# A change to a kernel

A Trainium2 kernel in raw Bass. Each change is traced through the code before it is run; then its result is given, and at the end why.

## The inputs

From the reference program:

~~~python
kernel_name = 'mk_conv_attn_hybrid_d2_conv_nchw256_r2_79b051'
~~~

The reference program's inputs, by name, type and shape:

~~~text
x: float32 [16, 128, 32, 32]
L0_conv_dw0_w: float32 [128, 1, 3, 3]
L0_conv_dw0_bn: float32 [4, 128]
L0_conv_ffn0_w1: float32 [256, 128]
L0_conv_ffn0_bn1: float32 [4, 256]
L0_conv_ffn0_w2: float32 [128, 256]
L0_conv_ffn0_bn2: float32 [4, 128]
L0_conv_qkv_w: float32 [4, 64, 32]
L0_conv_qkv_bn: float32 [4, 4, 64]
L0_conv_qdw_w: float32 [64, 1, 5, 5]
L0_conv_qdw_bn: float32 [4, 64]
L0_conv_attn_bias: float32 [4, 49]
L0_conv_proj_w: float32 [128, 128]
L0_conv_proj_bn: float32 [4, 128]
L0_conv_dw1_w: float32 [128, 1, 3, 3]
L0_conv_dw1_bn: float32 [4, 128]
L0_conv_ffn1_w1: float32 [256, 128]
L0_conv_ffn1_bn1: float32 [4, 256]
L0_conv_ffn1_w2: float32 [128, 256]
L0_conv_ffn1_bn2: float32 [4, 128]
L1_attn_ln_gamma: float32 [128]
L1_attn_ln_beta: float32 [128]
L1_attn_Wq: float32 [128, 128]
L1_attn_bq: float32 [128]
L1_attn_Wk: float32 [128, 128]
L1_attn_bk: float32 [128]
L1_attn_Wv: float32 [128, 128]
L1_attn_bv: float32 [128]
L1_attn_Wpos: float32 [128, 128]
L1_attn_u_bias: float32 [4, 32]
L1_attn_v_bias: float32 [4, 32]
L1_attn_Wout: float32 [128, 128]
L1_attn_bout: float32 [128]
L1_ffn_Wg: float32 [128, 8]
L1_ffn_bg: float32 [8]
L1_ffn_W1: float32 [8, 128, 512]
L1_ffn_b1: float32 [8, 512]
L1_ffn_W2: float32 [8, 512, 128]
L1_ffn_b2: float32 [8, 128]
~~~

## The kernel

This version passes the check below. Parts that the changes do not touch are left out, as marked.

~~~python
from contextlib import ExitStack
import numpy as np
import concourse.bass as bass
from concourse import mybir
F32 = mybir.dt.float32
F32R = mybir.dt.float32r
ALU = mybir.AluOpType
ACT = mybir.ActivationFunctionType
AX = mybir.AxisListType
C = 128
T = 1024
P = 128
TT = T // P
HALF = 512
# ... lines 15 to 17 left out
class Chain:
    def __init__(self, sem, per):
        self.sem, self.per = sem, per
    def begin(self, eng, n):
        self.eng, self.base, self.k = eng, n * self.per, 0
    def step(self, instruction):
        instruction.then_inc(self.sem, 1)
        self.k += 1
        self.eng.wait_ge(self.sem, self.base + self.k)
    def end(self):
        assert self.k == self.per, (self.k, self.per)
# ... lines 29 to 36 left out
def moe_phase(nc, NB, x_dram, out_dram, wg, bg, w1, b1, w2, b2, ident_dram, lower_dram):
# ... lines 38 to 43 left out
    with ExitStack() as ctx:
        def sb(name, shape, dt=F32):
            return ctx.enter_context(nc.sbuf_tensor("moe_" + name, shape, dt))
        def sem(name):
            return ctx.enter_context(nc.semaphore("moe_" + name))
        def psum(name, shape):
            return ctx.enter_context(nc.psum_tensor("moe_" + name, shape, F32))
        ident = sb("ident", [P, P])
# ... lines 52 to 105 left out
        norm_chain = Chain(sem("norm_step"), 3)
        gate_chain = Chain(sem("gate_step"), 9)
# ... lines 108 to 130 left out
        def _(sp):
            sp.dma_start(ident[:], ident_dram).then_inc(weights_loaded, 16)
# ... lines 133 to 190 left out
        def _(act):
# ... lines 192 to 211 left out
            def weigh(n, k, first):
                act.wait_ge(diff_ready, n + 1)
                act.activation(flat(gate[:]), flat(diff[:]), ACT.Exp).then_inc(exp_ready, 1)
# ... lines 215 to 217 left out
        def _(dve):
# ... lines 219 to 235 left out
            def variance(n, k, first):
# ... lines 237 to 239 left out
                dve.tensor_scalar(var[:], total[:], 1.0 / C, 1e-5, ALU.mult, ALU.add).then_inc(var_ready, 1)
            def normalise(n, k, first):
                dve.wait_ge(rstd_ready, n + 1)
                dve.wait_ge(centred, n + 1)
                dve.tensor_tensor(xc[:], xc[:], col_bcast(rstd[:], C), ALU.mult).then_inc(normed, 1)
# ... lines 245 to 279 left out
            def residual(n, k):
                dve.wait_ge(gate_spread[0], 16 * n + 16)
                for half in range(2):
                    part = slice(half * HALF, (half + 1) * HALF)
                    dve.wait_ge(out_done, GROUPS * n + half + 1)
                    dve.tensor_tensor(acc[k][:, part], out_ps[:, half, :], x[k][:, part], ALU.add).then_inc(out_used, 1)
            def add_group(n, k, q):
                e, half = divmod(q, 2)
                part = slice(half * HALF, (half + 1) * HALF)
# ... lines 289 to 295 left out
                dve.tensor_tensor(scaled[:], out_ps[:, half, :], gate_all[:, e, part], ALU.mult).then_inc(out_used, 1)
                dve.wait_ge(out_used, GROUPS * n + 2 + q + 1)
                dve.tensor_tensor(acc[k][:, part], acc[k][:, part], scaled[:], ALU.add).then_inc(summed, 1)
# ... lines 299 to 309 left out
        def _(pe):
            def turn_x(n, k, first):
# ... lines 312 to 314 left out
                for t in range(TT):
                    last = pe.transpose(turn[:, t * P:(t + 1) * P], x[k][:, t * P:(t + 1) * P], ident[:])
                last.then_inc(x_turned, 1)
            def turn_norm(n, k, first):
                pe.wait_ge(normed, n + 1)
                for t in range(TT):
                    last = pe.transpose(turn[:, t * P:(t + 1) * P], xc[:, t, :], ident[:])
                last.then_inc(norm_turned, 1)
            def logits(n, k, first):
# ... lines 324 to 327 left out
                for t in range(TT):
                    cols = slice(t * P, (t + 1) * P)
# ... lines 330 to 332 left out
            def turn_gates(n, k, first):
                pe.wait_ge(gates_ready, n + 1)
                for t in range(TT):
                    last = pe.transpose(turn[0:E, t * P:(t + 1) * P], logit[:, t, :], ident[:])
                last.then_inc(gates_turned, 1)
            def run(n, k, ahead):
                def biases():
                    pe.wait_ge(gateT_ready, n + 1)
                    for half in range(2):
                        part = slice(half * HALF, (half + 1) * HALF)
                        if not (isinstance(n, int) and n == 0):
                            pe.wait_ge(out_used, GROUPS * n + half - 1)
                        pe.matmul(out_ps[:, half, :], b2s[:], gateT[k][:, part], start=True, stop=True).then_inc(out_done, 1)
                def first_product(g):
                    e, half, m = g // (2 * MC), g // MC % 2, g % MC
                    part = slice(half * HALF, (half + 1) * HALF)
                    rows = slice(m * P, (m + 1) * P)
                    pe.wait_ge(gelu_done, CHUNKS * n + max(g - NH + 1, 0))
                    for j, (w, a) in enumerate(((w1h, xnh[k]), (w1l, xnh[k]), (w1h, xnl[k]))):
                        last = pe.matmul(hid_ps[:, g % NH, :], w[:, e, rows], a[:, part], start=(j == 0), stop=(j == 2))
# ... lines 353 to 376 left out
HEADS = 4
DH = C // HEADS
# ... lines 379 to 385 left out
def attention_phase(nc, NB, x_dram, y_dram, gamma, beta, w_qkv, bq, bk, bv, u_bias, v_bias, pos_stack, pos_t,
                    w_out, b_out, ident_dram, rot_dram, keys_dram, masks_dram, heads_dram):
    SCALE = 1.0 / float(np.sqrt(C))
    with ExitStack() as ctx:
        def sb(name, shape, dt=F32):
            return ctx.enter_context(nc.sbuf_tensor("att_" + name, shape, dt))
        def sem(name):
            return ctx.enter_context(nc.semaphore("att_" + name))
        def psum(name, shape):
            return ctx.enter_context(nc.psum_tensor("att_" + name, shape, F32))
        ident = sb("ident", [P, P])
# ... lines 397 to 452 left out
        norm_chain = Chain(sem("norm_step"), 3)
        turned_back = sem("turned_back")
        rot_chain = Chain(sem("rot_step"), 3)
        context_chain = Chain(sem("context_step"), 4)
        block = ctx.enter_context(nc.Block())
        before = {0: ["R0"], 1: ["R1"], 2: ["M1"], 3: ["M2"], 4: ["M3"], 5: ["M4"], 6: ["M6"], 7: ["X"]}
        after = {1: ["M0"], 5: ["M5"], 6: ["M7"]}
        image_items = {(0, 1): "V", (0, 3): "TX", (1, 0): "O", (1, 3): "TN", (2, 0): "Q", (2, 2): "K"}
        first_items = ["TX", "TN", "Q", "K", "R0", "R1"] + [f"M{i}" for i in range(TT)] + ["X"]
# ... lines 462 to 468 left out
        OF_NEXT_IMAGE = ("TX", "TN", "Q", "K")
        FIRST = len(first_items)
        def is_first(n):
            return isinstance(n, int) and n == 0
        def is_last(n):
            return isinstance(n, int) and n == NB - 1
        def number_of(n, name, h=None):
            ahead = order[:order.index((name, h))]
            if is_first(n):
# ... lines 478 to 481 left out
        def prepared_number(n, name):
            return first_items.index(name) if is_first(n) else number_of(n - 1, name)
        left_out = len(OF_NEXT_IMAGE) + 2 + TT + 1
        LAST_O = FIRST - 1 + len(order) * NB - left_out
        def image_loop(eng, prologue, step):
            for number, item in enumerate(first_items):
                prologue(item, number)
            def image(n):
                number = number_of(n, *order[0])
                for h in range(HEADS):
                    for i in range(STEPS):
                        placed = []
                        for names in (before[i], after.get(i, []) + ([image_items[h, i]] if (h, i) in image_items else [])):
                            numbered = []
                            for name in names:
# ... lines 497 to 499 left out
                                if is_first(n) and name == "O":
# ... lines 501 to 512 left out
        def _(sp):
            sp.dma_start(ident[:], ident_dram).then_inc(loaded, 16)
# ... lines 515 to 526 left out
            def load_stack(h):
                rows = slice(h * DH, (h + 1) * DH)
                for j, (a, b) in enumerate(((qh, kh), (ql, kh), (qh, kl))):
                    to = slice(j * DH, (j + 1) * DH)
                    sp.dma_start(raw(qs[to, h, :]), raw(a[rows, :])).then_inc(stack_loaded[h], 16)
                    sp.dma_start(raw(ks[to, h, :]), raw(b[rows, :])).then_inc(stack_loaded[h], 16)
# ... lines 533 to 537 left out
            def image(n):
# ... lines 539 to 541 left out
                if not is_first(n):
# ... lines 543 to 563 left out
        def _(pool):
# ... lines 565 to 583 left out
            def step(n, h, i, before, after):
# ... lines 585 to 588 left out
                pool.tensor_tensor(w[:, a:b], w[:, a:b], w[:, T:T + b - a], ALU.add).then_inc(band_step, 1)
                pool.wait_ge(band_step, J + 1)
                pool.tensor_tensor(w[:, a:b], w[:, a:b], w[:, T + b - a:T + 2 * (b - a)], ALU.add).then_inc(band_done, 1)
                if not (is_first(n) and h == 0 and i == 0):
# ... lines 593 to 598 left out
        def _(act):
# ... lines 600 to 602 left out
            def consume(item, number, image, head):
                if item in ("V", "TN", "Q", "K"):
# ... lines 605 to 609 left out
                elif item == "Q":
                    act.activation(qk[:], scratch[:, 0:T], ACT.Identity, bias=bias_q[:]).then_inc(scratch_read, 1)
                elif item == "K":
# ... lines 613 to 627 left out
            def take_sums(hh):
                act.wait_ge(sums_done, STEPS * hh + STEPS)
                if not is_first(hh):
# ... lines 631 to 633 left out
            def step(n, h, i, before, after):
                J = HEADS * STEPS * n + STEPS * h + i
                act.wait_ge(scores_done, J + 1)
                if not is_first(n) or STEPS * h + i >= 2:
# ... lines 638 to 640 left out
                act.activation(weights[i % 2][:, 0:width], score_ps[:, 0:width], ACT.Exp, scale=SCALE).then_inc(exps_done, 1)
                if not (is_first(n) and h == 0 and i == 0):
                    high_of(J - 1, i - 1, early=is_first(n) and h == 0 and i < 3)
                for item in before:
                    consume(*item)
                if i == 1 and not (is_first(n) and h == 0):
# ... lines 647 to 655 left out
        def _(dve):
            dve.wait_ge(loaded, 17 * 16)
            dve.tensor_copy(identr[:], ident[:])
# ... lines 659 to 665 left out
            low_rows = slice(2 * DH, 3 * DH)
# ... lines 667 to 675 left out
            dve.tensor_scalar(v_less_u[:], head_of[:], vec[:, 6:7], None, ALU.mult).then_inc(split_step, 1)
            dve.tensor_scalar(mask_u[:], head_of[:], vec[:, 5:6], None, ALU.mult).then_inc(split_step, 1)
            dve.wait_ge(split_step, 8)
            dve.tensor_tensor(v_less_u[:], v_less_u[:], mask_u[:], ALU.subtract).then_inc(setup_step, 1)
            dve.tensor_tensor(bias_q[:], vec[:, 2:3], vec[:, 5:6], ALU.add).then_inc(setup_step, 1)
            dve.wait_ge(setup_ps, 1)
            dve.tensor_copy(flat(pos_bias[:]), scratch[:, 0:2 * HEADS])
            dve.tensor_tensor(bias_out[:], scratch[:, 2 * HEADS:2 * HEADS + 1], vec[:, 7:8], ALU.add).then_inc(setup_step, 1)
            dve.wait_ge(setup_step, 5)
            def rotate(half, number, image, head):
                part = slice(half * HALF, (half + 1) * HALF)
                rot_chain.begin(dve, 2 * (HEADS * image + head) + half)
                dve.wait_ge(scratch_filled, number + 1)
                dve.scalar_tensor_tensor(turned[:, 0, :], scratch[:, 0:HALF], pos_bias[:, 0, head:head + 1], cos_t[:, part], ALU.add, ALU.mult)
                ins = dve.scalar_tensor_tensor(turned[:, 1, :], scratch[:, HALF:2 * HALF], pos_bias[:, 1, head:head + 1], sin_t[:, part], ALU.add, ALU.mult)
                ins.then_inc(scratch_read, 1)
                dve.wait_ge(scratch_read, number + 1)
                rot_chain.step(dve.tensor_tensor(rotated_f[:], turned[:, 0, :], turned[:, 1, :], ALU.add))
                rot_chain.step(dve.tensor_copy(rot_h[head % 2][:, part], rotated_f[:]))
                rot_chain.step(dve.tensor_tensor(rot_l[head % 2][:, part], rotated_f[:], raw(rot_h[head % 2][:, part]), ALU.subtract))
                rot_chain.end()
            def consume(item, number, image, head):
# ... lines 698 to 704 left out
                elif item == "TX":
                    norm_chain.begin(dve, image)
                    dve.wait_ge(scratch_filled, number + 1)
                    norm_chain.step(dve.tensor_reduce(total[:], scratch_tiles, AX.X, ALU.add))
                    norm_chain.step(dve.tensor_scalar(mean[:], total[:], 1.0 / C, None, ALU.mult))
# ... lines 710 to 716 left out
                elif item == "O":
                    dve.wait_ge(scratch_filled, number + 1)
                    dve.wait_ge(y_loaded, 16 * image + 16)
                    dve.scalar_tensor_tensor(y[:], scratch[:, 0:T], bias_out[:], y[:], ALU.add, ALU.add).then_inc(scratch_read, 1)
            def variance(n):
                dve.wait_ge(squared, n + 1)
                norm_chain.step(dve.tensor_reduce(total[:], sq[:], AX.X, ALU.add))
                norm_chain.end()
                dve.tensor_scalar(var[:], total[:], (1.0 + 1e-5) / C, 1e-10, ALU.mult, ALU.add).then_inc(var_ready, 1)
            def normalise(n):
                dve.wait_ge(rstd_ready, n + 1)
                dve.tensor_tensor(xc[:], xc[:], col_bcast(rstd[:], C), ALU.mult).then_inc(normed, 1)
# ... lines 729 to 733 left out
            def split_q(n):
                dve.wait_ge(scratch_read, prepared_number(n, "Q") + 1)
                if not is_first(n):
# ... lines 737 to 740 left out
            def split_k(n):
                dve.wait_ge(scratch_read, prepared_number(n, "K") + 1)
# ... lines 743 to 745 left out
            def divide_sums(hh, h, stage):
                low = slice(DH, 2 * DH)
                if stage == 0:
                    context_chain.begin(dve, hh)
# ... lines 750 to 755 left out
                elif stage == 2:
                    context_chain.step(dve.tensor_tensor(sums_rest[:], sums_rest[:], sums[0:DH, :], ALU.add))
                    context_chain.end()
                else:
                    dve.wait_ge(turned_back, hh + 1)
                    dve.tensor_tensor(context[h * DH:(h + 1) * DH, :], sums_rest[:], recip_all[:], ALU.mult).then_inc(context_ready, 1)
            def prologue(item, number):
# ... lines 763 to 768 left out
                elif item == "Q":
                    split_q(0)
                elif item == "K":
                    split_k(0)
            later = {(0, 5): variance, (0, 7): normalise, (1, 4): split_z, (2, 1): split_q, (2, 3): split_k}
            def step(n, h, i, before, after):
# ... lines 775 to 778 left out
                if 2 <= i < 6 and not (is_first(n) and h == 0):
# ... lines 780 to 787 left out
        def _(pe):
# ... lines 789 to 804 left out
            def by_bank(a, b):
                while a < b:
                    end = min(b, (a // HALF + 1) * HALF)
                    yield a, end
                    a = end
            def scores(h, i):
                keys = slice(i * P, (i + 1) * P)
# ... lines 812 to 816 left out
                stacked = ks[:, h, keys]
# ... lines 818 to 820 left out
                for kt, r in ((keys_h, rh), (keys_h, rl), (keys_l, rh)):
                    for c, d in by_bank(a, T):
                        products.append((c, d, kt[:, 0, keys], r[:, c:d]))
                    for c, d in by_bank(0, a):
                        products.append((c, d, kt[:, 1, keys], r[:, c + 1:d + 1]))
                    products.append((nxt, nxt + b - a, kt[:, 1, keys], r[:, a + 1:b + 1]))
# ... lines 827 to 830 left out
            def maxima(h, i):
                tile = slice(i * P, (i + 1) * P)
                after_tile = slice(i * P + 1, (i + 1) * P + 1)
# ... lines 834 to 848 left out
            def fill(item, number, image, head):
                pe.wait_ge(scratch_read, number)
                if item == "TX":
                    pe.wait_ge(x_loaded, 16 * image + 16)
                    for t in range(TT):
                        last = pe.transpose(scratch[:, t * P:(t + 1) * P], x[:, t * P:(t + 1) * P], ident[:])
                elif item == "TN":
                    pe.wait_ge(normed, image + 1)
                    for t in range(TT):
                        last = pe.transpose(scratch[:, t * P:(t + 1) * P], xc[:, t, :], ident[:])
                elif item in ("Q", "K"):
                    pe.wait_ge(z_low, image + 1)
                    w = 0 if item == "Q" else 1
# ... lines 862 to 866 left out
                elif item[0] == "R":
                    part = slice(int(item[1]) * HALF, (int(item[1]) + 1) * HALF)
                    pe.wait_ge(stack_loaded[head], 96 * (image + 1))
                    last = total_up(scratch, [(s * HALF, (s + 1) * HALF, posw[:, head, s, :], qs[0:3 * DH, head, part])
# ... lines 871 to 877 left out
                elif item == "X":
                    for t in range(TT):
                        last = pe.transpose(scratch[0:1, t * P:(t + 1) * P], neg_max[:, t:t + 1], ident[:])
# ... lines 881 to 885 left out
            def sum_values(n, h, i):
                J = HEADS * STEPS * n + STEPS * h + i
                pe.wait_ge(weights_ready, J + 1)
                if i == 0:
                    if h == 0:
                        pe.wait_ge(scratch_read, number_of(n, "V") + 1)
                    if not (is_first(n) and h == 0):
                        pe.wait_ge(sums_read, HEADS * n + h)
                both = vals[:, i, h, :, :].rearrange("p a d -> p (a d)")
                for part in (weights_h[i % 2], weights_l[i % 2]):
                    for c in (0, HALF):
                        last = pe.matmul(sum_ps[0:3 * DH, c:c + HALF], both, part[:, c:c + HALF],
                                         start=(i == 0 and part is weights_h[i % 2]), stop=(i == STEPS - 1 and part is weights_l[i % 2]))
                last.then_inc(sums_done, 1)
            def step(n, h, i, before, after):
                J = HEADS * STEPS * n + STEPS * h + i
                if not (is_first(n) and h == 0 and i == 0):
# ... lines 903 to 915 left out
                elif not is_first(n):
                    sum_values(n - 1, HEADS - 1, STEPS - 2 + i)
                for item in after:
                    fill(*item)
            image_loop(pe, lambda item, number: fill(item, number, 0, 0), step)
            for i in (STEPS - 2, STEPS - 1):
                sum_values(NB - 1, HEADS - 1, i)
            fill("O", LAST_O, NB - 1, 0)
SIDE = 32
WS = 7
NW = 5
WIN = WS * WS
WINDOWS = NW * NW
# ... lines 929 to 934 stand in the diff
AT_WINDOW_SCALE = 0.25
def conv_phase(nc, NB, x_dram, y_dram, bn_dram, taps_dram, qtaps_dram, ffn_in_dram, ffn_out_dram, qk_dram, v_dram,
               proj_dram, bias_dram, group_dram, ident_dram):
    with ExitStack() as ctx:
        def sb(name, shape, dt=F32):
            return ctx.enter_context(nc.sbuf_tensor("conv_" + name, shape, dt))
        def sem(name):
            return ctx.enter_context(nc.semaphore("conv_" + name))
        ident, group = sb("ident", [P, P]), sb("group", [P, P])
        bnp = sb("bnp", [P, 4, len(BN)])
        scale, shift, root = (sb(s, [P, len(BN)]) for s in ("scale", "shift", "root"))
        minus_half = sb("minus_half", [P, len(BN)])
        taps, qtaps = sb("taps", [P, 2, 9]), sb("qtaps", [P, 25])
        w_in, w_out = sb("w_in", [P, 2, 2 * C]), sb("w_out", [P, 2, 2, C])
        w_qk, w_v, w_proj = sb("w_qk", [P, 4, C]), sb("w_v", [P, 2, 64]), sb("w_proj", [P, C])
        bias = sb("bias", [P, HEADS * WIN])
        x, xo = sb("x", [P, T]), sb("xo", [P, T])
        stats, squares, parts = sb("stats", [P, 2, 6]), sb("squares", [P, 4]), sb("parts", [P, 2])
        gm, gsq, gshift = (sb(s, [P, 2]) for s in ("gm", "gsq", "gshift"))
        gvar, grstd = sb("gvar", [P, 1]), sb("grstd", [P, 1])
        xp = sb("xp", [P, SIDE + 2, SIDE + 2])
        x1 = sb("x1", [P, T])
        hidden = sb("hidden", [P, 2, T])
        branch = sb("branch", [P, T])
# ... lines 959 to 964 stand in the diff
        score = sb("score", [P, SLOTS, HEADS * WIN])
        most, total, recip = (sb(s, [P, SLOTS * HEADS]) for s in ("most", "total", "recip"))
        prob = sb("prob", [P, SLOTS, HEADS, 64])
        probT = sb("probT", [P, 2 * SLOTS, P])
        mixed = sb("mixed", [P, WINDOWS * WIN])
        projected = sb("projected", [P, WINDOWS, WIN])
        x3 = sb("x3", [P, SIDE + 2, SIDE + 2])
        x4 = sb("x4", [P, T])
        branch4 = sb("branch4", [P, T])
        y = sb("y", [P, T])
        zero = [xp[:], x2[:], x3[:], qp[:], q[:, SLOTS * QROW:], keys[0][:], keys[1][:], values[:], prob[:], gshift[:, 1:2]]
        ZEROED, LOADED = len(zero), 11 * 16
        NT = 4
        tile = [ctx.enter_context(nc.psum_tensor(f"conv_tile{r}", [P, 2 * HALF], F32)) for r in range(NT)]
        loaded, const_set, zeroed, root_ready, fold_step, folded = (
            sem(s) for s in ("loaded", "const_set", "zeroed", "root_ready", "fold_step", "folded"))
        tile_filled = [sem(f"tile{r}_filled") for r in range(NT)]
# ... lines 982 to 1000 stand in the diff
        assert len(main_items) % NT == 0 and FIRST % NT == 0
        def is_first(n):
            return isinstance(n, int) and n == 0
        def is_last(n):
            return isinstance(n, int) and n == NB - 1
        def items_of(n):
            return [m for m in main_items if not (is_first(n) and m in F1) and not (is_last(n) and m in NEXT)]
        def place(n, item):
            if n is None:
                at, whole = first_items.index(item), 0
            else:
                skipped = 0 if is_first(n) else len(F1)
                at, whole = FIRST - skipped + items_of(n).index(item), len(main_items) // NT * n
            return at % NT, whole + at // NT
        LAST_F1 = FIRST - len(F1) + len(main_items) * (NB - 1) + len(items_of(NB - 1))
# ... lines 1016 to 1026 left out
        def bank_cols(j):
            return j // 10 * HALF + j % 10 * WIN
# ... lines 1029 to 1034 left out
        def _(sp):
            for to, of in ((ident[:], ident_dram), (group[:], group_dram), (bnp[:], bn_dram), (taps[:], taps_dram),
                           (qtaps[:], qtaps_dram), (w_in[:], ffn_in_dram), (w_out[:], ffn_out_dram), (w_qk[:], qk_dram),
                           (w_v[:], v_dram), (w_proj[:], proj_dram), (bias[:], bias_dram)):
                sp.dma_start(to, of).then_inc(loaded, 16)
# ... lines 1040 to 1043 left out
            def turn(n):
# ... lines 1045 to 1047 left out
                if not is_first(n):
# ... lines 1049 to 1052 left out
        def used(eng, where):
            eng.wait_ge(tile_used[where[0]], where[1] + 1)
        def filled(eng, where):
            eng.wait_ge(tile_filled[where[0]], where[1] + 1)
        def prepared(n, item):
            return place(None, item) if is_first(n) else place(n - 1, item)
        def last_ffn(n, item):
            return last_place(item) if is_last(n) else place(n + 1, item)
        @block.gpsimd
        def _(pool):
# ... lines 1063 to 1069 left out
            def add_branch(n):
                used(pool, prepared(n, "F0c"))
                if not is_first(n):
                    pool.wait_ge(x3_ready, n)
                pool.tensor_tensor(x2[:, 0:SIDE, 0:SIDE], image(branch), image(x1), ALU.add).then_inc(x2_ready, 1)
            def add_last(n):
                used(pool, last_ffn(n, "F1c"))
                if not is_first(n):
                    pool.wait_ge(stored, 16 * n)
                pool.tensor_tensor(y[:], branch4[:], x4[:], ALU.add).then_inc(y_step, 1)
                pool.wait_ge(y_step, n + 1)
                pool.wait_ge(xo_loaded, 16 * n + 16)
                pool.tensor_tensor(y[:], y[:], xo[:], ALU.add).then_inc(y_ready, 1)
# ... lines 1083 to 1086 left out
            def turn(n):
                if not is_first(n):
# ... lines 1089 to 1094 left out
        def _(act):
# ... lines 1096 to 1098 left out
            def batch_norm(where, out, source, name, func=ACT.Identity, rows=slice(0, P), last=True):
                ins = act.activation(out, source, func, bias=col(shift, name)[rows, :], scale=col(scale, name)[rows, :])
                if last:
                    ins.then_inc(tile_used[where[0]], 1)
            def ffn(where, number, out):
                for j, item in enumerate("abc"):
                    at = where(f"F{number}{item}")
                    filled(act, at)
# ... lines 1107 to 1110 left out
            def ffn0(n):
                if not is_first(n):
                    act.wait_ge(x2_ready, n)
                ffn(lambda item: prepared(n, item), 0, branch)
            def ffn1(n):
                if not is_first(n):
                    act.wait_ge(y_step, n)
                ffn(lambda item: last_ffn(n, item), 1, branch4)
            def turn(n):
                act.wait_ge(x2_ready, n + 1)
                for row in range(NW):
                    cut = x2[:, row * WS:(row + 1) * WS, :].rearrange("p r (w c) -> p w r c", w=NW)
                    ins = act.activation(xw[:, row * NW:(row + 1) * NW, :].rearrange("p w (r c) -> p w r c", r=WS), cut, ACT.Copy)
# ... lines 1124 to 1131 stand in the diff
                    batch_norm(at, inside[:, s:s + k, 0:WS, :], source, "q", last=(s > 0))
                for g in range(2):
                    at = place(n, f"K{g}")
                    filled(act, at)
                    for h in range(HEADS):
                        rows = slice(h * DH, (h + 1) * DH)
                        for s, k in ((0, 10), (10, SLOTS - 10)):
# ... lines 1139 to 1144 stand in the diff
                    first, k = 16 * v, min(16, WINDOWS - 16 * v)
                    for low in range(2):
                        rows = slice(64 * low, 64 * low + WIN)
                        source = tile[at[0]][rows, 0:k * 64].rearrange("p (w a d) -> p w a d", w=k, a=2)
                        ins = act.activation(values[rows, first:first + k, :, low * DH:(low + 1) * DH], source, ACT.Copy)
# ... lines 1150 to 1157 stand in the diff
                    filled(act, at)
                    act.activation(flat(probT[:, 8 * j:8 * j + k, :]), tile[at[0]][:, 0:k * P], ACT.Copy).then_inc(tile_used[at[0]], 1)
                for name, out, bn, func in (("A", mixed, "value", ACT.Relu), ("P", projected, "proj", ACT.Identity)):
                    for j, (first, k) in enumerate(((0, 20), (20, WINDOWS - 20))):
                        at = place(n, f"{name}{j}")
                        filled(act, at)
                        banks = [(w, min(10, k - w)) for w in range(0, k, 10)]
                        for w, kk in banks:
                            to = out[:, first + w:first + w + kk, :] if name == "P" else out[:, (first + w) * WIN:(first + w + kk) * WIN]
                            source = tile[at[0]][:, bank_cols(w):bank_cols(w) + kk * WIN]
                            if name == "P":
                                to = flat(to)
                            batch_norm(at, to, source, bn, func, last=(w == banks[-1][0]))
# ... lines 1171 to 1174 left out
        def _(dve):
# ... lines 1176 to 1178 left out
            dve.tensor_scalar(root[:], bnp[:, 3, :], EPS, None, ALU.add).then_inc(fold_step, 1)
            dve.wait_ge(root_ready, 1)
            dve.tensor_tensor(scale[:], bnp[:, 0, :], root[:], ALU.mult).then_inc(fold_step, 1)
            dve.wait_ge(fold_step, 2)
            dve.tensor_tensor(shift[:], bnp[:, 2, :], scale[:], ALU.mult).then_inc(fold_step, 1)
            dve.wait_ge(fold_step, 3)
            dve.tensor_tensor(shift[:], bnp[:, 1, :], shift[:], ALU.subtract).then_inc(fold_step, 1)
            for j, name in enumerate(("dw0", "dw1")):
                dve.tensor_scalar(taps[:, j, :], taps[:, j, :], col(scale, name), None, ALU.mult).then_inc(fold_step, 1)
            dve.wait_ge(fold_step, 6)
            dve.tensor_scalar(taps[:, :, 4:5], taps[:, :, 4:5], 1.0, None, ALU.add).then_inc(fold_step, 1)
# ... lines 1190 to 1199 stand in the diff
                    if j == 0:
# ... lines 1201 to 1207 stand in the diff
                chain.end()
            def moments_of(n):
                moment_chain.begin(dve, n)
                dve.wait_ge(x_loaded, 16 * n + 16)
                for c in range(2):
                    ins = dve.bn_stats(stats[:, c, :], x[:, c * HALF:(c + 1) * HALF])
                moment_chain.step(ins)
                quarters = flat(stats[:]).rearrange("p (q k) -> p q k", k=3)
                means, deviations = quarters[:, :, 1], quarters[:, :, 2]
                moment_chain.step(dve.tensor_tensor(squares[:], means, means, ALU.mult))
                moment_chain.step(dve.scalar_tensor_tensor(squares[:], deviations, 4.0 / T, squares[:], ALU.mult, ALU.add))
                moment_chain.end()
                dve.tensor_reduce(parts[:, 0:1], means, AX.X, ALU.add)
                dve.tensor_reduce(parts[:, 1:2], squares[:], AX.X, ALU.add).then_inc(moments_ready, 1)
            def group_norm(n):
                group_chain.begin(dve, n)
                at = prepared(n, "G")
                filled(dve, at)
                dve.tensor_copy(gm[:], tile[at[0]][:, 0:2]).then_inc(tile_used[at[0]], 1)
                used(dve, at)
                group_chain.step(dve.tensor_tensor(gsq[:, 0:1], gm[:, 0:1], gm[:, 0:1], ALU.mult))
                group_chain.step(dve.tensor_tensor(gsq[:, 1:2], gm[:, 1:2], gsq[:, 0:1], ALU.subtract))
                dve.tensor_scalar(gvar[:], gsq[:, 1:2], EPS, None, ALU.add).then_inc(gvar_ready, 1)
                dve.wait_ge(grstd_ready, n + 1)
                group_chain.step(dve.scalar_tensor_tensor(gshift[:, 0:1], gm[:, 0:1], -1.0, grstd[:], ALU.mult, ALU.mult))
                group_chain.end()
                dve.tensor_scalar(xp[:, 1:SIDE + 1, 1:SIDE + 1], image(x), grstd[:], gshift[:, 0:1], ALU.mult, ALU.add).then_inc(xp_ready, 1)
                dve.wait_ge(xp_ready, n + 1)
                if not is_first(n):
                    dve.wait_ge(x2_ready, n)
                convolve(conv0_chain, n, image(x1), xp, taps[:, 0, :], 3, SIDE, SIDE, "dw0", x1_ready)
# ... lines 1239 to 1245 stand in the diff
                    filled(dve, at)
                    k = min(4, SLOTS - 4 * j)
                    for s in range(0, k, 2):
                        kk = min(2, k - s)
                        source = tile[at[0]][:, s // 2 * HALF:s // 2 * HALF + kk * HEADS * WIN].rearrange("p (s m) -> p s m", s=kk)
                        ins = dve.scalar_tensor_tensor(score[:, 4 * j + s:4 * j + s + kk, :], source, AT_WINDOW_SCALE,
                                                       bias[:].unsqueeze(1).to_broadcast([P, kk, HEADS * WIN]), ALU.mult, ALU.add)
                    ins.then_inc(tile_used[at[0]], 1)
                for j in range(4):
                    used(dve, place(n, f"S{j}"))
                by_head = score[:].rearrange("p s (h m) -> p (s h) m", h=HEADS)
                softmax_chain.step(dve.tensor_reduce(most[:], by_head, AX.X, ALU.max))
                dve.tensor_tensor(by_head, by_head, col_bcast(most[:], WIN), ALU.subtract).then_inc(shifted, 1)
                if not is_last(n):
                    moments_of(n + 1)
                dve.wait_ge(exps_ready, n + 1)
                weights = prob[:].rearrange("p s h m -> p (s h) m")[:, :, 0:WIN]
                softmax_chain.step(dve.tensor_reduce(total[:], weights, AX.X, ALU.add))
                softmax_chain.step(dve.reciprocal(recip[:], total[:]))
                softmax_chain.step(dve.tensor_tensor(weights, weights, col_bcast(recip[:], WIN), ALU.mult))
                softmax_chain.end()
                if not is_last(n):
                    group_norm(n + 1)
                for j in range(2):
                    used(dve, place(n, f"P{j}"))
                for row in range(NW):
                    k = min(WS, SIDE - row * WS)
                    for first, windows, width in ((0, NW - 1, WS), (NW - 1, 1, SIDE - (NW - 1) * WS)):
                        def cut(t, border):
                            part = t[:, border + row * WS:border + row * WS + k, border + first * WS:border + first * WS + windows * width]
                            return part.rearrange("p r (w c) -> p r w c", w=windows)
                        w = row * NW + first
                        add = projected[:, w:w + windows, :].rearrange("p w (r c) -> p r w c", r=WS)[:, 0:k, :, 0:width]
                        ins = dve.tensor_tensor(cut(x3, 1), cut(x2, 0), add, ALU.add)
                ins.then_inc(x3_ready, 1)
                dve.wait_ge(x3_ready, n + 1)
                if not is_first(n):
# ... lines 1283 to 1289 left out
        def _(pe):
            pe.wait_ge(loaded, LOADED)
            pe.wait_ge(zeroed, ZEROED)
            def begin(where):
                pe.wait_ge(tile_used[where[0]], where[1])
                return tile[where[0]]
            def ffn(where, number, source):
                for j in range(2):
                    at = where(f"F{number}{'ab'[j]}")
                    to = begin(at)
                    for c in (0, HALF):
                        last = pe.matmul(to[:, c:c + HALF], w_in[:, number, j * C:(j + 1) * C], source[:, c:c + HALF], start=True, stop=True)
                    last.then_inc(tile_filled[at[0]], 1)
                at = where(f"F{number}c")
                to = begin(at)
                for j in range(2):
                    used(pe, where(f"F{number}{'ab'[j]}"))
                for c in (0, HALF):
                    for j in range(2):
                        last = pe.matmul(to[:, c:c + HALF], w_out[:, number, j, :], hidden[:, j, c:c + HALF], start=(j == 0), stop=(j == 1))
                last.then_inc(tile_filled[at[0]], 1)
            def moments_mean(n):
                at = prepared(n, "G")
                to = begin(at)
                pe.wait_ge(moments_ready, n + 1)
                pe.matmul(to[:, 0:2], group[:], parts[:], start=True, stop=True).then_inc(tile_filled[at[0]], 1)
# ... lines 1316 to 1321 left out
            def by_windows(to, products):
                begun = set()
                for w, first, count, slot in products:
                    while count:
                        k = min(count, 10 - slot % 10)
                        last = pe.matmul(to[:, bank_cols(slot):bank_cols(slot) + k * WIN], w, flat(xw[:, first:first + k, :]),
                                         start=slot // 10 not in begun, stop=True, skip_group_check=True)
                        begun.add(slot // 10)
                        first, slot, count = first + k, slot + k, count - k
                return last
            def prologue():
                moments_mean(0)
                ffn0(0)
            def turn(n):
                pe.wait_ge(xw_ready, n + 1)
                at = place(n, "Q")
                last = by_windows(begin(at), [(w_qk[:, 0, :], 0, SLOTS, 0), (w_qk[:, 1, :], SLOTS, WINDOWS - SLOTS, 0)])
                last.then_inc(tile_filled[at[0]], 1)
                for g in range(2):
                    at = place(n, f"K{g}")
# ... lines 1342 to 1347 stand in the diff
                    for j in range(min(16, WINDOWS - 16 * v)):
                        for low in range(2):
                            last = pe.matmul(to[64 * low:64 * low + WIN, 64 * j:64 * j + 64], xw[:, 16 * v + j, :], w_v[:, low, :], start=True, stop=True)
# ... lines 1351 to 1369 stand in the diff
                for j in range(4):
                    at = place(n, f"T{j}")
                    to = begin(at)
                    for t in range(min(8, 2 * SLOTS - 8 * j)):
                        slot, pair = divmod(8 * j + t, 2)
                        last = pe.transpose(to[:, t * P:(t + 1) * P], prob[:, slot, 2 * pair:2 * pair + 2, :].rearrange("p h m -> p (h m)"), ident[:])
                    last.then_inc(tile_filled[at[0]], 1)
                for v in range(2):
                    used(pe, place(n, f"V{v}"))
                for j in range(4):
                    used(pe, place(n, f"T{j}"))
                for j, (first, k) in enumerate(((0, 20), (20, WINDOWS - 20))):
                    at = place(n, f"A{j}")
                    to = begin(at)
                    for w in range(k):
                        group_of, slot = divmod(first + w, SLOTS)
                        for pair in range(2):
                            last = pe.matmul(to[64 * pair:64 * pair + 64, bank_cols(w):bank_cols(w) + WIN], values[:, first + w, pair, :],
                                             probT[:, 2 * slot + pair, 64 * group_of:64 * group_of + WIN], start=True, stop=True)
                    last.then_inc(tile_filled[at[0]], 1)
                for j, (first, k) in enumerate(((0, 20), (20, WINDOWS - 20))):
                    at = place(n, f"P{j}")
                    to = begin(at)
                    used(pe, place(n, f"A{j}"))
                    for w in range(0, k, 10):
                        kk = min(10, k - w)
                        last = pe.matmul(to[:, bank_cols(w):bank_cols(w) + kk * WIN], w_proj[:],
                                         mixed[:, (first + w) * WIN:(first + w + kk) * WIN], start=True, stop=True)
                    last.then_inc(tile_filled[at[0]], 1)
# ... lines 1399 to 1401 left out
def tables():
    rate = np.repeat(np.exp(np.arange(0, C, 2) * (-np.log(10000.0) / C)), 2)[:, None]
    place = np.arange(T)[None, :]
    odd = (np.arange(C) % 2)[:, None]
    angle = (T - 1 - place) * rate
    rot = np.stack([np.cos(angle), np.sin(angle) * (2 * odd - 1)])
    keys = np.stack([np.where(odd, np.cos(m * rate), np.sin(m * rate)) for m in (place, place - T)])
# ... lines 1409 to 1414 left out
    return {name: np.ascontiguousarray(a.astype(np.float32)) for name, a in
            (("heads", np.arange(C)[:, None] // DH == np.arange(HEADS)[None, :]), ("rot", rot), ("keys", keys), ("masks", masks), ("lower", lower), ("ident", np.eye(P)))}
# ... lines 1417 to 1421 left out
def window_bias(attn_bias):
    places = [(r, c) for r in range(WS) for c in range(WS)]
    offsets = {}
    index = np.array([[offsets.setdefault((abs(a - c), abs(b - d)), len(offsets)) for c, d in places] for a, b in places])
    out = np.zeros((2, 64, HEADS, WIN), np.float32)
    out[:, :WIN] = attn_bias[:, index].transpose(1, 0, 2)
    return out.reshape(P, HEADS * WIN)
def conv_layout(v):
# ... lines 1430 to 1434 left out
    rows = np.array([[h * DH + c for c in range(kd)] for h in range(HEADS)])
    qkv = get("qkv_w")
    qk = np.zeros((C, 4, C), np.float32)
    for kind in range(2):
        for g in range(2):
            for h in range(HEADS):
                block = qkv[h, kind * kd:(kind + 1) * kd, :]
                qk[from_x[h * DH:(h + 1) * DH][:, None], 2 * kind + g, (rows[h] + g * kd)[None, :]] = block.T
# ... lines 1443 to 1447 left out
    def put(name, params, at=slice(0, C)):
# ... lines 1449 to 1454 left out
    qkv_bn, qdw = get("qkv_bn"), get("qdw_w").reshape(HEADS, kd, 25)
    qtaps = np.zeros((C, 25), np.float32)
    for h in range(HEADS):
        put("value", qkv_bn[h, :, 2 * kd:], slice(h * dv, (h + 1) * dv))
        for g in range(2):
            at = rows[h] + g * kd
            put("q", qkv_bn[h, :, :kd], at)
            put(("k_first", "k_second")[g], qkv_bn[h, :, kd:2 * kd], at)
            put("qdw", get("qdw_bn").reshape(4, HEADS, kd)[:, h], at)
            qtaps[at] = qdw[h]
# ... lines 1465 to 1468 left out
    return dict(bn=bn, taps=taps, qtaps=qtaps, ffn_in=ffn_in, ffn_out=ffn_out, qk=qk, value=value.reshape(C, 2, 64),
                proj=get("proj_w").T, window_bias=window_bias(get("attn_bias")), group=group)
def program(nc, NB, a, out):
    after_conv = nc.dram_tensor("after_conv", [NB, C, T], F32, kind="Internal").ap()
    after_attention = nc.dram_tensor("after_attention", [NB, C, T], F32, kind="Internal").ap()
    conv_phase(nc, NB, a["x"], after_conv, a["bn"], a["taps"], a["qtaps"], a["ffn_in"], a["ffn_out"], a["qk"], a["value"],
               a["proj"], a["window_bias"], a["group"], a["ident"])
    attention_phase(nc, NB, after_conv, after_attention, a["gamma"], a["beta"], a["w_qkv"], a["bq"], a["bk"], a["bv"],
                    a["u_bias"], a["v_bias"], a["pos_stack"], a["pos_rows"], a["w_out"], a["b_out"], a["ident"], a["rot"],
                    a["keys"], a["masks"], a["heads"])
    moe_phase(nc, NB, after_attention, out, a["wg"], a["bg"], a["w1"], a["b1"], a["w2"], a["b2"], a["ident"], a["lower"])
# ... lines 1480 to 1503 left out
~~~

## The check

Each version is built for the chip and then run in the instruction-level simulator with its race detector on. The run must end, and the outputs must be finite and agree with the reference within bounds. A version can fail by a data race, a semaphore race, a deadlock, NaN or inf, wrong values, a read of memory that it has not written, or a refusal by the build. The simulator fills memory that was never written with NaN and refuses most reads of bytes that still belong to an earlier tile.

## Change 1, to the kernel above

~~~diff
--- before.py
+++ after.py
@@ -929,6 +929,7 @@
 SLOTS = (WINDOWS + 1) // 2
 PITCH = WS + 2
 QROW = PITCH * WS
+QTAPS_PE = 11
 EPS = 1e-5
 BN = ("dw0", "ffn0_in0", "ffn0_in1", "ffn0_out", "q", "k_first", "k_second", "value", "qdw", "proj",
       "dw1", "ffn1_in0", "ffn1_in1", "ffn1_out")
@@ -959,6 +960,7 @@
         x2 = sb("x2", [P, NW * WS, NW * WS])
         xw = sb("xw", [P, WINDOWS, WIN])
         qp = sb("qp", [P, SLOTS * PITCH + 4, WS + 4])
+        tap_products = sb("tap_products", [P, QTAPS_PE, P])
         q = sb("q", [P, SLOTS * QROW + 2])
         keys = [sb(f"keys{g}", [P, SLOTS, HEADS, WIN]) for g in range(2)]
         values = sb("values", [P, WINDOWS, 2, 64])
@@ -982,19 +984,20 @@
         tile_used = [sem(f"tile{r}_used") for r in range(NT)]
         x_loaded, moments_ready, gvar_ready, grstd_ready, xp_ready, x1_ready = (
             sem(s) for s in ("x_loaded", "moments_ready", "gvar_ready", "grstd_ready", "xp_ready", "x1_ready"))
-        x2_ready, xw_ready, q_ready, shifted, exps_ready = (
-            sem(s) for s in ("x2_ready", "xw_ready", "q_ready", "shifted", "exps_ready"))
+        x2_ready, xw_ready, shifted, exps_ready = (
+            sem(s) for s in ("x2_ready", "xw_ready", "shifted", "exps_ready"))
         x3_ready, x4_ready, xo_loaded, y_step, y_ready, stored = (
             sem(s) for s in ("x3_ready", "x4_ready", "xo_loaded", "y_step", "y_ready", "stored"))
         moment_chain = Chain(sem("moment_step"), 3)
         group_chain = Chain(sem("group_step"), 3)
         conv0_chain = Chain(sem("conv0_step"), 8)
         conv1_chain = Chain(sem("conv1_step"), 8)
-        qconv_chain = Chain(sem("qconv_step"), 24)
+        qconv_chain = Chain(sem("qconv_step"), 25 - QTAPS_PE)
         softmax_chain = Chain(sem("softmax_step"), 4)
         block = ctx.enter_context(nc.Block())
         first_items = ["G", "F0a", "F0b", "F0c"]
-        main_items = (["Q", "K0", "K1", "V0", "V1"] + ["F1a", "F1b", "F1c"] + [f"S{j}" for j in range(4)] + ["G"]
+        main_items = (["Q", "K0", "K1"] + [f"C{j}" for j in range(4)] + [f"S{j}" for j in range(4)] + ["V0", "V1"]
+                      + ["F1a", "F1b", "F1c"] + ["G"]
                       + [f"T{j}" for j in range(4)] + ["A0", "A1", "P0", "P1", "F0a", "F0b", "F0c"])
         FIRST, F1 = len(first_items), ("F1a", "F1b", "F1c")
         NEXT = ("G", "F0a", "F0b", "F0c")
@@ -1124,8 +1127,6 @@
                 ins.then_inc(xw_ready, 1)
                 at = place(n, "Q")
                 filled(act, at)
-                if not is_first(n):
-                    act.wait_ge(q_ready, n)
                 inside = qp[:, 2:2 + SLOTS * PITCH, 2:2 + WS].rearrange("p (s r) c -> p s r c", r=PITCH)
                 for s, k in ((0, 10), (10, SLOTS - 10)):
                     source = tile[at[0]][:, bank_cols(s):bank_cols(s) + k * WIN].rearrange("p (s r c) -> p s r c", s=k, r=WS)
@@ -1139,6 +1140,8 @@
                             source = tile[at[0]][rows, bank_cols(s):bank_cols(s) + k * WIN].rearrange("p (s m) -> p s m", s=k)
                             batch_norm(at, keys[g][rows, s:s + k, h, :], source, ("k_first", "k_second")[g], rows=rows,
                                        last=(h == HEADS - 1 and s > 0))
+                act.wait_ge(shifted, n + 1)
+                act.activation(prob[:, :, :, 0:WIN], score[:].rearrange("p s (h m) -> p s h m", h=HEADS), ACT.Exp).then_inc(exps_ready, 1)
                 for v in range(2):
                     at = place(n, f"V{v}")
                     filled(act, at)
@@ -1150,8 +1153,6 @@
                     ins.then_inc(tile_used[at[0]], 1)
                 if not is_first(n):
                     ffn1(n - 1)
-                act.wait_ge(shifted, n + 1)
-                act.activation(prob[:, :, :, 0:WIN], score[:].rearrange("p s (h m) -> p s h m", h=HEADS), ACT.Exp).then_inc(exps_ready, 1)
                 for j in range(4):
                     at = place(n, f"T{j}")
                     k = min(8, 2 * SLOTS - 8 * j)
@@ -1190,10 +1191,14 @@
             dve.tensor_scalar(qtaps[:], qtaps[:], col(scale, "qdw"), None, ALU.mult).then_inc(fold_step, 1)
             dve.wait_ge(fold_step, 8)
             dve.wait_ge(zeroed, ZEROED)
+            of_channel = qtaps[:, 25 - QTAPS_PE:25].unsqueeze(2).to_broadcast([P, QTAPS_PE, P])
+            dve.tensor_tensor(tap_products[:], ident[:].unsqueeze(1).to_broadcast([P, QTAPS_PE, P]), of_channel, ALU.mult)
             dve.tensor_copy(gshift[:, 0:1], gshift[:, 1:2]).then_inc(folded, 1)
             def convolve(chain, n, out, source, weights, taps_a_side, rows, width, bn, ready):
                 chain.begin(dve, n)
                 steps = [(dy, dx) for dy in range(taps_a_side) for dx in range(taps_a_side)]
+                if ready is None:
+                    steps = steps[:chain.per]
                 for j, (dy, dx) in enumerate(steps):
                     shifted_in = source[:, dy:dy + rows, dx:dx + width]
                     tap = weights[:, j:j + 1]
@@ -1201,7 +1206,7 @@
                         ins = dve.tensor_scalar(out, shifted_in, tap, col(shift, bn), ALU.mult, ALU.add)
                     else:
                         ins = dve.scalar_tensor_tensor(out, shifted_in, tap, out, ALU.mult, ALU.add)
-                    if j == len(steps) - 1:
+                    if ready is not None and j == len(steps) - 1:
                         ins.then_inc(ready, 1)
                     else:
                         chain.step(ins)
@@ -1239,7 +1244,12 @@
             def turn(n):
                 used(dve, place(n, "Q"))
                 convolve(qconv_chain, n, q[:, 0:SLOTS * QROW].rearrange("p (r c) -> p r c", c=WS), qp, qtaps[:], 5,
-                         SLOTS * PITCH, WS, "qdw", q_ready)
+                         SLOTS * PITCH, WS, "qdw", None)
+                for j in range(4):
+                    at = place(n, f"C{j}")
+                    filled(dve, at)
+                    part = slice(4 * j * QROW, min(4 * j + 4, SLOTS) * QROW)
+                    dve.tensor_tensor(q[:, part], q[:, part], tile[at[0]][:, 0:part.stop - part.start], ALU.add).then_inc(tile_used[at[0]], 1)
                 softmax_chain.begin(dve, n)
                 for j in range(4):
                     at = place(n, f"S{j}")
@@ -1342,6 +1352,30 @@
                     first = SLOTS * g
                     last = by_windows(begin(at), [(w_qk[:, 2 + g, :], first, min(SLOTS, WINDOWS - first), 0)])
                     last.then_inc(tile_filled[at[0]], 1)
+                used(pe, place(n, "Q"))
+                for j in range(4):
+                    at = place(n, f"C{j}")
+                    to = begin(at)
+                    rows, end = 4 * j * PITCH, min(4 * j + 4, SLOTS) * PITCH
+                    for t in range(QTAPS_PE):
+                        dy, dx = divmod(25 - QTAPS_PE + t, 5)
+                        last = pe.matmul(to[:, 0:(end - rows) * WS], tap_products[:, t, :], qp[:, rows + dy:end + dy, dx:dx + WS],
+                                         start=(t == 0), stop=(t == QTAPS_PE - 1))
+                    last.then_inc(tile_filled[at[0]], 1)
+                for g in range(2):
+                    used(pe, place(n, f"K{g}"))
+                for j in range(4):
+                    at = place(n, f"S{j}")
+                    to = begin(at)
+                    for c in {0: (0, 1), 1: (2,), 2: (3,), 3: ()}[j]:
+                        used(pe, place(n, f"C{c}"))
+                    for s in range(min(4, SLOTS - 4 * j)):
+                        slot = 4 * j + s
+                        c = s // 2 * HALF + s % 2 * HEADS * WIN
+                        for g in range(2):
+                            last = pe.matmul(to[64 * g:64 * g + 64, c:c + HEADS * WIN], q[:, slot * QROW:slot * QROW + 64],
+                                             keys[g][:, slot, :, :].rearrange("p h m -> p (h m)"), start=True, stop=True)
+                    last.then_inc(tile_filled[at[0]], 1)
                 for v in range(2):
                     at = place(n, f"V{v}")
                     to = begin(at)
@@ -1351,19 +1385,6 @@
                     last.then_inc(tile_filled[at[0]], 1)
                 if not is_first(n):
                     ffn1(n - 1)
-                pe.wait_ge(q_ready, n + 1)
-                for g in range(2):
-                    used(pe, place(n, f"K{g}"))
-                for j in range(4):
-                    at = place(n, f"S{j}")
-                    to = begin(at)
-                    for s in range(min(4, SLOTS - 4 * j)):
-                        slot = 4 * j + s
-                        c = s // 2 * HALF + s % 2 * HEADS * WIN
-                        for g in range(2):
-                            last = pe.matmul(to[64 * g:64 * g + 64, c:c + HEADS * WIN], q[:, slot * QROW:slot * QROW + 64],
-                                             keys[g][:, slot, :, :].rearrange("p h m -> p (h m)"), start=True, stop=True)
-                    last.then_inc(tile_filled[at[0]], 1)
                 if not is_last(n):
                     moments_mean(n + 1)
                 pe.wait_ge(softmax_chain.sem, 4 * n + 4)
~~~

### Trace

1. The diff, in order.
 - `QTAPS_PE = 11`. New SBUF `tap_products` [128, 11, 128] fp32.
 - `q_ready` is removed, and `qconv_chain` goes from 24 to 14 steps.
 - `main_items` gains C0..C3; S moves ahead of V and F1.
 - ACT drops its `q_ready` wait before writing `qp`; the Exp moves ahead of V.
 - DVE builds `tap_products`; `convolve` accepts `ready=None`; `turn` adds four PSUM parts into `q`.
 - PE gains the C products, and its S block moves before V.

2. Space. `tap_products` takes 11·128·4 = 5632 B per partition. The printed conv tensors, largest first: keys 20384, prob 13312, probT 13312, values 12800, score 10192, x and xo 8192, hidden 8192, and the rest. They total near 160 KB with the new one, far below about 208 KiB. PSUM stays at 4 tiles of 2 banks, all 8 banks.

3. Item counting. 3+4+4+2+3+1+4+4+3 = 28, and 28 % 4 = 0, so the assert holds. For n=0 the positions are Q 4 (tile 0), K0 5 (1), K1 6 (2), C0 7 (3), C1 8 (0), C2 9 (1), C3 10 (2), S0 11 (3), S1 12 (0), S2 13 (1), S3 14 (2), V0 15 (3), V1 16 (0), G 17 (1), T0 18 (2). Image 0 has 25 items and ends at 28. Image 1 starts at 4-3 plus 28 for `whole`, which is 29: contiguous. PE issues Q, K, C, S, V, `ffn1(n - 1)`, `moments_mean(n + 1)`, T, A, P, matching the list.

4. Chain count. `steps[:chain.per]` keeps taps 0..13. With `ready` None every one calls `chain.step`, giving 14 = per. `conv0_chain` and `conv1_chain` still take 8 steps plus a ready increment. PE taps are 25-11+t = 14..24, so `divmod` gives (2,4) to (4,4). Each tap is used once.

5. Who writes `tap_products` before PE reads it? DVE does, after `wait_ge(fold_step, 8)`. The increments are root 1, scale 2, shift 3 and 4, taps 5 and 6, centre tap 7, qtaps 8, so `qtaps` is scaled. `ident` has been loaded if DVE's start wait covers `loaded`; that wait is in left-out lines, but `bnp` shares the same semaphore. The write has no increment of its own. It is followed on the same engine by the `folded` copy and then by incremented work such as `xp_ready` and `x1_ready`. The Trainium skill calls VectorE's queue strict FIFO. PE reaches C(0) after `used(pe, place(n, "Q"))`, where ACT consumed Q(0). ACT waits `x2_ready`, which pool raises after F0c is used and adds `x1`. DVE's x1 convolution lies behind the build. Thus the order exists through the data flow.

6. Are the values right? `tap_products[p,t,c] = ident[p,c]*qtaps[p,14+t]` is diagonal, so lhsT.T @ qp scales each channel. Both broadcast operands are [128, 11, 128]. The shift `qdw` enters once, at j == 0 on DVE. Other channels contribute 0 times finite values, since `qp` is zeroed throughout and PE waits `ZEROED`.

7. Bounds of the C products. C0: rows 0..36, 36·7 = 252 fp32 = 1008 B, inside one bank. C3: rows 108, end 117, with dy 4 reaching row 121 = 13·9+4, the size of `qp`. Columns dx 4 to 11 equal WS+4. The part is 756..819, which is 63 columns, matching 9·7. The moving operand is 3-D beside a 2-D output with the same element count and order; every step lies within the partition. No printed line or page refuses that.

8. Does S read `q` before C's sum? S0: slot 3 reads columns 189..252, and column 252 belongs to C1; the code waits C0 and C1. S1: slot 7 ends at 504, in C2, awaited. S2: slot 11 ends at 756, in C3, awaited. S3: slot 12 reads 756..819, whose last column is the zeroed tail. While S0 runs, DVE may add C2 at 504 and up, which is disjoint. The DVE add starts after the chain's 14th wait, and it has only one PSUM input. `q` is overwritten in the next image after DVE itself waited `filled` for all four S items, so the PE reads are over.

9. The removed `act.wait_ge(q_ready, n)`: can ACT overwrite `qp` for image n while image n-1 still reads it? In turn n-1 ACT waited `shifted >= n`. DVE raises that after its 14 taps and after `filled` for C0..C3, so both DVE and PE have finished reading `qp`. This closes the WAR hazard with no named wait. `keys` is protected likewise, since `shifted` follows the S fills. PE reads the new `qp` after `used(pe, Q)`, raised by the second ACT write (s = 10); the first write lies ahead of it in ACT's FIFO.

10. Exp earlier. It writes `prob` for n after ACT consumed T0..T3 of n-1, and those fills mean PE's transposes are done. `score` for n is complete at `shifted`, and DVE rewrites it only after `exps_ready`. `values` for n is written after A(n-1) was consumed. `xw` is rewritten after V was consumed.

11. Circular wait? For n=0, C0 needs F0c used, C1 needs Q used, C2 needs K0, C3 needs K1: all ACT work ahead of its `shifted` wait. S0 needs C0 and C1 used by DVE, whose loop depends only on PE fills already issued. S1, S2 and S3 need C1, C2 and C3. DVE then consumes S and raises `shifted`; ACT runs Exp and then V. V0 needs S0 used, V1 needs S1. For n=1, `ffn1(0)` follows V on both PE and ACT. F1 needs S tiles or V used, both ahead. DVE's path to `shifted` does not need F1(n-1). G follows F1, and `moments_ready` is raised just after `shifted`. DVE consumes G after softmax, and ACT's Exp no longer waits on `ffn1`. No cycle appears in the printed lines.

12. Tile semaphores. Each tile's `tile_used` rises only after its own fill, and the next fill begins after that use. ACT and DVE increments on one tile are therefore serialized by PE, including C1 (DVE) after Q (ACT) on tile 0. A bank is never written while read. Each C group opens with start at t == 0 and closes at t == 10 with no other group in its bank.

13. Weighing. No fault was followed to a failure. The riskiest access is ACT's rewrite of `qp` against PE's C products, closed by `act.wait_ge(shifted, n + 1)` in the previous turn together with DVE's `filled(dve, at)` on C. What remains is any unseen use of `q_ready` and the builder's view of the 3-D moving operand. The forecast is that the version passes.

Verdict before the run: it passes the check (chance of passing: 88 in 100).

### Result

The version passed the check.

## Why change 1 passed

A near version failed with a data race:

~~~text
RaceCondition: Single-core race (core 0)
READ(conv_q) without proper synchronization with prior op WRITE(conv_q) which is DVE instruction #57, but this READ is only synchronized with DVE instructions through #56.
Prior Instruction I-494 : DVE TensorTensor wait:S[conv_tile0_filled]>=3 out=[dt.float32@conv_q_set+252:[[821, 128], [1, 252]]] in=[dt.float32@conv_q_set+252:[[821, 128], [1, 252]], dt.float32@conv_tile0_set:[[1024, 128], [1, 252]]] op=AluOpType.add  update:S[conv_tile0_used]++1
[cut]
~~~

From that version to this one:

~~~diff
--- before.py
+++ after.py
@@ -1368,5 +1368,6 @@
                     at = place(n, f"S{j}")
                     to = begin(at)
-                    used(pe, place(n, f"C{j}"))
+                    for c in {0: (0, 1), 1: (2,), 2: (3,), 3: ()}[j]:
+                        used(pe, place(n, f"C{c}"))
                     for s in range(min(4, SLOTS - 4 * j)):
                         slot = 4 * j + s
~~~

The place most easily broken is the end of each S block's read. In PE's S loop, slot s reads `q[:, slot * QROW:slot * QROW + 64]`, with QROW = 63, so it takes one column beyond its own 63. Slot 3 reads columns 189 to 252, while DVE's C0 add covers 0 to 251 and C1 covers 252 to 503. S0 therefore needs two adds. Likewise S1's slot 7 reaches 504, in C2, and S2's slot 11 reaches 756, in C3. The passing line `for c in {0: (0, 1), 1: (2,), 2: (3,), 3: ()}[j]` waits for exactly these before the matmuls.

The near version had `used(pe, place(n, f"C{j}"))`, so S0 waited for C0 only. Its message names the DVE add on `conv_q_set+252` with length 252, waiting `conv_tile0_filled` >= 3. That is C1 in image 0: item 8, tile 0, third fill. The read was synchronized through DVE #56 and the write is #57. The reader is cut off; likely it is S0's slot 3 matmul.

The rule comes from the message and the code: a read must be ordered after every write to its bytes, the extra column included. Whether a chip would read stale data there is not run. That column would then hold the DVE taps without PE's part.

The trace in hindsight. The forecast was right. Step 8 decided it: "slot 3 reads columns 189..252, and column 252 belongs to C1" recounts correctly, as do 504 in C2, 756 in C3 and 819 in the tail. Step 13 ranked the `qp` rewrite as riskiest, yet the near run broke at the `q` overlap that step 8 had closed. Step 5 rested partly on left-out lines (DVE's start wait and the waits around `x1`), and step 13 left open an unseen use of `q_ready` and the builder's view of the 3-D moving operand. The pass settles these for the build and the simulator, not for a chip.

To carry over. When a producer's single completion is split into parts with a semaphore each, compute every consumer's full read range, padding columns included, and check that its waits cover each part that range touches.
